# Two-layer graph convolution with residual, then top-one routed expert feed-forward block

A Trainium2 kernel in Tile, and a series of changes to it. Each change is traced through the code, then its result is given.

Edges arrive as 320 columns of 125, and a loop over twenty groups of sixteen columns builds one-hot matrices on VectorE, multiplies them on TensorE and copies the counts on ScalarE into `C[b]`. The generators in `chains` slip other vector work into that loop: `step` advances them, first `first_parts`, which makes the three bfloat16 parts of `h3[0]`, and then `window_parts` for the six window jobs of a layer. A second window pass gives layer two, `add_d` adds the graph output to `x` through `wst`, and tokens are then sorted by expert, gathered, run through two matmuls and scattered. `tc.manual_schedule()` keeps the written order, and Tile derives the semaphores from the accesses in that order. PSUM is shared by tags: `A` and `m` have three slots each, `ph` and `pa` one each.

## The inputs

The reference program's inputs, by name, type and shape:

~~~text
x: float32 [1250, 512]
src: int32 [40000]
dst: int32 [40000]
L0_gnn_W1: float32 [512, 16]
L0_gnn_b1: float32 [16]
L0_gnn_W2: float32 [16, 512]
L0_gnn_b2: float32 [512]
L0_ffn_Wr: float32 [512, 8]
L0_ffn_br: float32 [8]
L0_ffn_W1: float32 [8, 512, 256]
L0_ffn_b1: float32 [8, 256]
L0_ffn_W2: float32 [8, 256, 512]
L0_ffn_b2: float32 [8, 512]
~~~

## The kernel

This version passes the check below.

~~~python
from contextlib import ExitStack
import concourse.bass as bass
import concourse.tile as tile
from concourse import mybir
from concourse.masks import make_identity
from concourse._compat import with_exitstack
F32 = mybir.dt.float32
F32R = mybir.dt.float32r
BF16 = mybir.dt.bfloat16
F16 = mybir.dt.float16
I32 = mybir.dt.int32
AF = mybir.ActivationFunctionType
ALU = mybir.AluOpType
AX = mybir.AxisListType
PSUM = bass.MemoryType.PSUM
DRAM = bass.MemoryType.DRAM
P = 125
NT = 10
N = P * NT
NCH = 320
BLOCKS = [(0, 128, 8), (128, 128, 12), (256, 64, 4)]
SPANS = [(0, 64, 6, 8), (64, 128, 8, 6), (128, 192, 10, 4), (192, 256, 12, 4), (256, 320, 4, 8)]
G = 16
ROFF = [0, 8, 20]
NREL = 24
PADL = 6
BW = 636
D = 512
KD = D // 128
F = 16
NE = 8
H = 256
EPS = 1e-5
LNC = [(0, 500), (500, 1000), (1000, 1250)]
C_R, C_W, C_M = F, F + NE, F + NE + F + 1
NA = C_M + 1
NS = 17
NS0 = 14
KZ = 65
KB = 32 + NE
NX = NA - C_R
DX = D + 2
NW = D + NX
@with_exitstack
def gnn_ffn_kernel(
    ctx: ExitStack,
    tc: tile.TileContext,
    x: bass.AP,
    xT: bass.AP,
    src: bass.AP,
    dst: bass.AP,
    g_w1: bass.AP,
    g_b1: bass.AP,
    g_w2: bass.AP,
    g_b2: bass.AP,
    f_wr: bass.AP,
    f_br: bass.AP,
    f_w1: bass.AP,
    f_b1: bass.AP,
    f_w2: bass.AP,
    f_b2: bass.AP,
    out: bass.AP,
):
    nc = tc.nc
    V = nc.vector
    A = nc.scalar
    MM = nc.tensor.matmul
    ctx.enter_context(tc.manual_schedule())
    ctx.enter_context(nc.allow_low_precision(reason="whole numbers, exact in their types"))
    const = ctx.enter_context(tc.tile_pool(name="const", bufs=1))
    dram = ctx.enter_context(tc.tile_pool(name="dram", bufs=1, space=DRAM))
    res = ctx.enter_context(tc.tile_pool(name="res", bufs=1))
    ps = ctx.enter_context(tc.tile_pool(name="ps", bufs=1, space=PSUM))
    rp = ctx.enter_context(tc.tile_pool(name="rp", bufs=1))
    build = ExitStack()
    Cp = build.enter_context(tc.tile_pool(name="Cp", bufs=1, side="right"))
    wk = build.enter_context(tc.tile_pool(name="wk", bufs=1, side="right"))
    edges = ExitStack()
    ed = edges.enter_context(tc.tile_pool(name="ed", bufs=1, side="right"))
    first = ExitStack()
    xp = first.enter_context(tc.tile_pool(name="xp", bufs=1))
    wtile = const.tile([128, 512], BF16, name="wtile")
    V.memset(wtile, 0.0)
    act0 = const.tile([128, 1], F32, name="act0")
    V.memset(act0, 1.0)
    A.activation(act0, act0, AF.Sqrt)
    def keep_warm(dest, n):
        for _ in range(n):
            MM(dest, wtile[:, :128], wtile[:, :dest.shape[1]], start=True, stop=True)
    pwarm = ps.tile([128, 512], F32, name="pwarm", tag="A", bufs=3)
    keep_warm(pwarm, 11)
    idx = {}
    for name, a in (("src", src), ("dst", dst)):
        idx[name] = const.tile([128, 3, P], I32, name=f"idx_{name}")
        nc.sync.dma_start(idx[name][:, 0:2, :],
                          a[64 * P:].rearrange("(b q p) -> q b p", b=2, p=P))
        nc.sync.dma_start(idx[name][:, 2, :], a[:128 * P].rearrange("(q p) -> q p", p=P))
    wa = const.tile([128, KD, NA], F32, name="wa")
    w17 = xp.tile([F + 1, D], F32, name="w17", tag="junk")
    nc.sync.dma_start(w17[:F], g_w2)
    nc.sync.dma_start(w17[F:], g_b2[None, :])
    nc.sync.dma_start(wa[:, :, :F], g_w1.rearrange("(k p) f -> p k f", p=128))
    nc.sync.dma_start(wa[:, :, C_R:C_W], f_wr.rearrange("(k p) e -> p k e", p=128))
    xs = res.tile([P, NT, D], F32, name="xs")
    xTs = xp.tile([128, KD, N], F32, name="xTs")
    for name, T0, T1 in (("T", 0, 1), ("x", 0, 1), ("T", 1, 2), ("x", 1, 2), ("T", 2, 3), ("x", 2, 5)):
        if name == "x":
            for p0, p1 in ((0, 112), (112, P)):
                nc.sync.dma_start(
                    xs[p0:p1, 2 * T0:2 * T1, :].rearrange("p (T j) d -> p T (j d)", j=2),
                    x.rearrange("(T p j) d -> p T (j d)", j=2, p=P)[p0:p1, T0:T1])
        else:
            n0, n1 = LNC[T0]
            nc.sync.dma_start(xTs[:, :, n0:n1], xT[:, :, n0:n1])
    w1 = res.tile([128, NE, KD, H], F32, name="w1")
    for e in range(NE):
        nc.sync.dma_start(w1[:, e], f_w1[e].rearrange("(k p) h -> p k h", p=128))
    ident = const.tile([128, 128], F32, name="ident")
    make_identity(nc, ident)
    identb = const.tile([128, 128], BF16, name="identb")
    A.copy(identb, ident)
    iota16 = ed.tile([128, 128, G], BF16, name="iota16")
    nc.gpsimd.iota(iota16, pattern=[[1, 128], [0, G]], base=0, channel_multiplier=0,
                   allow_small_or_imprecise_dtypes=True)
    ones512 = ed.tile([128, 128], F32, name="ones512")
    nc.gpsimd.memset(ones512, 1.0 / D)
    nc.gpsimd.memset(wa[:, :, C_M:], 1.0 / D)
    lim = const.tile([128, 3], F32, name="lim")
    nc.gpsimd.memset(lim[:64, 1:2], 9.0)
    nc.gpsimd.memset(lim[64:, 1:2], 11.0)
    nc.gpsimd.memset(lim[:64, 0:1], 5.0)
    nc.gpsimd.memset(lim[64:, 0:1], 7.0)
    nc.gpsimd.memset(lim[:64, 2:3], 3.0)
    nc.gpsimd.memset(lim[64:, 2:3], 8192.0)
    one = const.tile([128, 1], F32, name="one")
    nc.gpsimd.memset(one, 1.0)
    eps = const.tile([128, 1], F32, name="eps")
    nc.gpsimd.memset(eps, EPS)
    onesb = const.tile([128, 128], BF16, name="onesb")
    nc.gpsimd.memset(onesb, 1.0)
    iota_x = ed.tile([128, BW], F16, name="iota_x")
    nc.gpsimd.iota(iota_x, pattern=[[1, BW]], base=-PADL, channel_multiplier=0,
                   allow_small_or_imprecise_dtypes=True)
    iota_row = const.tile([128, 128], F32, name="iota_row")
    nc.gpsimd.iota(iota_row, pattern=[[1, 128]], base=0, channel_multiplier=0,
                   allow_small_or_imprecise_dtypes=True)
    iota_p = const.tile([128, 1], F32, name="iota_p")
    nc.gpsimd.iota(iota_p, pattern=[[0, 1]], base=0, channel_multiplier=1,
                   allow_small_or_imprecise_dtypes=True)
    iota_pi = const.tile([128, 1], I32, name="iota_pi")
    nc.gpsimd.iota(iota_pi, pattern=[[0, 1]], base=0, channel_multiplier=1)
    ta = const.tile([P, NT], F32, name="ta")
    nc.gpsimd.iota(ta.rearrange("p (T j) -> p T j", j=2), pattern=[[250, 5], [1, 2]], base=1,
                   channel_multiplier=2, allow_small_or_imprecise_dtypes=True)
    iota_s = const.tile([P, NS, NT], F32, name="iota_s")
    nc.gpsimd.iota(iota_s, pattern=[[1, NS], [0, NT]], base=0, channel_multiplier=0,
                   allow_small_or_imprecise_dtypes=True)
    gb1 = const.tile([P, F], F32, name="gb1")
    br = const.tile([P, NE], F32, name="br")
    wraw = xp.tile([KZ, NW], F32, name="wraw")
    fbr = xp.tile([KB, H + D], F32, name="fbr")
    nc.gpsimd.memset(wraw[:, :D], 0.0)
    nc.gpsimd.memset(fbr, 0.0)
    def late_loads():
        nc.sync.dma_start(gb1, g_b1[None, :].to_broadcast([P, F]))
        nc.sync.dma_start(br, f_br[None, :].to_broadcast([P, NE]))
        for i in range(3):
            nc.sync.dma_start(wraw[16 * i:16 * i + 16, :D], g_w2)
        for i in (48, 64):
            nc.sync.dma_start(wraw[i:i + 1, :D], g_b2[None, :])
        for i in (0, 32):
            nc.sync.dma_start(fbr[i:i + NE, :H], f_b1)
            nc.sync.dma_start(fbr[i:i + NE, H:], f_b2)
    isb = rp.tile([KB, 1], F32, name="isb")
    isi = rp.tile([KB, 1], I32, name="isi")
    reset = rp.tile([P, NE, NT], BF16, name="reset")
    reset_e = rp.tile([P, NT, NE], BF16, name="reset_e")
    tri = rp.tile([P, 128], BF16, name="tri")
    ones9 = rp.tile([128, NE + 1], F32, name="ones9")
    nti = rp.tile([128, NE + 1], I32, name="nti")
    wst = rp.tile([KZ, NW], F32R, name="wst")
    fb = rp.tile([KB, H + D], F32R, name="fb")
    z = rp.tile([P, NT, KZ], F32, name="z")
    def small_constants():
        V.tensor_scalar(isi, iota_pi[:KB], 31, None, op0=ALU.bitwise_and)
        V.tensor_scalar(tri, iota_row[:P], iota_p[:P], -1.0, op0=ALU.is_le, op1=ALU.mult)
        V.tensor_copy(isb, isi)
        V.memset(reset, 1.0)
        V.memset(reset_e, 1.0)
        V.memset(ones9, 1.0)
        V.memset(nti, 0)
        V.memset(reset[:, :, 0:1], 0.0)
        V.memset(reset_e[:, :, 0:1], 0.0)
        V.memset(z[:, :, 48:KZ], 0.0)
        V.memset(z[:, :, 48:KZ:16], 1.0)
        V.memset(a2[:, :, F:], 1.0)
    def weights_router():
        pwT = ps.tile([128, KD, KZ], F32, name="pwT", tag="m", bufs=3)
        for k in range(KD):
            nc.tensor.transpose(pwT[:, k, :], wraw[:, k * 128:(k + 1) * 128], ident[:KZ, :KZ])
        wT = xp.tile([128, KD, KZ], F32, name="wT")
        A.copy(wT, pwT)
        pwr = ps.tile([KZ, NX], F32, name="pwr", tag="m", bufs=3)
        for k in range(KD):
            MM(pwr, wT[:, k, :], wa[:, k, C_R:], start=(k == 0), stop=(k == KD - 1))
        A.copy(wraw[:, D:], pwr)
    def weights_high():
        A.copy(wst, wraw)
        A.copy(fb, fbr)
    def weights_low():
        for w, raw, r1 in ((wst, wraw, 49), (fb, fbr, KB)):
            V.tensor_sub(w[32:r1], raw[32:r1], w[32:r1].bitcast(F32))
    def split_index(pool, i, name):
        half = pool.tile([128, 3, P], I32, name=f"half_{name}", tag=f"t0{name}")
        V.tensor_scalar(half, i, 1, None, op0=ALU.arith_shift_right)
        q = pool.tile([128, 3, P], I32, name=f"q_{name}", tag=f"t1{name}")
        V.tensor_scalar(q, half, 8389.0, None, op0=ALU.mult)
        par = pool.tile([128, 3, P], I32, name=f"par_{name}")
        V.tensor_scalar(par, i, 1, None, op0=ALU.bitwise_and)
        V.tensor_scalar(q, q, 20, None, op0=ALU.arith_shift_right)
        return half, q, par
    def index_lo(pool, half, q, name):
        lo = pool.tile([128, 3, P], BF16, name=f"lo_{name}")
        V.scalar_tensor_tensor(lo, q, -float(P), half, op0=ALU.mult, op1=ALU.add)
        return lo
    def index_hi(pool, q, par, name):
        hi = pool.tile([128, 3, P], BF16, name=f"hi_{name}")
        V.scalar_tensor_tensor(hi, q, 2.0, par, op0=ALU.mult, op1=ALU.add)
        return hi
    def by_edge(pool, v, name, dt):
        p_ = ps.tile([P, NCH], v.dtype, name=f"pe_{name}", tag="m", bufs=3)
        for b in range(3):
            m0, n, _ = BLOCKS[b]
            nc.tensor.transpose(p_[:, m0:m0 + n], v[:n, b, :],
                                (identb if v.dtype == BF16 else ident)[:n, :n])
        v_ = pool.tile([P, NCH], dt, name=f"e_{name}")
        A.copy(v_, p_)
        return v_
    def bc(v, n=F):
        return v[:, :, None].to_broadcast([P, NT, n])
    phc = res.tile([P, NT, NA], F32, name="phc")
    ss = res.tile([P, NT], F32, name="ss")
    a2 = res.tile([P, NT, F + 1], F32, name="a2")
    x1 = res.tile([P, 2, NT], F32, name="x1")
    r1 = res.tile([P, 2, NT], F32, name="r1")
    sc = res.tile([P, NT], F32, name="sc")
    dinv = r1[:, 0]
    dinv2 = res.tile([P, NT], F32, name="dinv2")
    b1d = res.tile([P, NT, F], F32, name="b1d")
    C = [Cp.tile([128, 10 * W, n], BF16, name=f"C{b}") for b, (m0, n, W) in enumerate(BLOCKS)]
    B = [Cp.tile([n, BW], BF16, name=f"B{b}") for b, (m0, n, W) in enumerate(BLOCKS)]
    cnt = [Cp.tile([n, W // 2, 2], BF16, name=f"cnt{b}") for b, (m0, n, W) in enumerate(BLOCKS)]
    flag = wk.tile([1, 1], I32, name="flag")
    half, q, par = split_index(ed, idx["src"], "f")
    lo = index_lo(ed, half, q, "f")
    e_lo = by_edge(ed, lo, "lo", BF16)
    dmin = ed.tile([128, 3], I32, name="dmin")
    V.tensor_reduce(dmin, idx["dst"], axis=AX.X, op=ALU.min)
    dm2 = ed.tile([128, 3], I32, name="dm2")
    V.tensor_scalar(dm2, dmin, 1, None, op0=ALU.arith_shift_right)
    nd20 = ed.tile([128, 3], F32, name="nd20")
    V.tensor_scalar(nd20, dm2, -20.0, None, op0=ALU.mult)
    hi = index_hi(ed, q, par, "f")
    rel10 = ed.tile([128, 3, P], BF16, name="rel10")
    for b in range(3):
        A.activation(rel10[:, b], idx["dst"][:, b], AF.Identity, scale=10.0, bias=nd20[:, b:b + 1])
    small_constants()
    cb = ed.tile([128, 3, P], BF16, name="cb")
    V.tensor_add(cb, rel10, hi)
    pw = ps.tile([128, KD, F + 1], F32, name="pw", tag="m", bufs=3)
    for k in range(KD):
        nc.tensor.transpose(pw[:, k, :], w17[:, k * 128:(k + 1) * 128], ident[:F + 1, :F + 1])
    keep_warm(pwarm, 10)
    e_cb = by_edge(ed, cb, "cb", BF16)
    A.copy(wa[:, :, C_W:C_M], pw)
    pc = ps.tile([128, C_M], F32, name="pc", tag="m", bufs=3)
    for k in range(KD):
        MM(pc, ones512, wa[:, k, :C_M], start=(k == 0), stop=(k == KD - 1))
    olo = [ed.tile([P, 128, G], BF16, name=f"olo{i}") for i in range(2)]
    ocb = [ed.tile([P, 120, G], BF16, name=f"ocb{i}") for i in range(2)]
    for i in range(2):
        nc.gpsimd.memset(olo[i][:, P:, :], 0.0)
    nc.gpsimd.memset(C[0][:, 60:80, 0:64], 0.0)
    nc.gpsimd.memset(C[1][:, 100:120, 0:64], 0.0)
    late_loads()
    groups = []
    for m0, m1, W, nb in SPANS:
        b = [i for i, (a, n, _) in enumerate(BLOCKS) if a <= m0 < a + n][0]
        groups += [(g, W, nb, b) for g in range(m0, m1, G)]
    chains = []
    def step(n):
        for _ in range(n):
            while chains:
                c = chains.pop(0)
                try:
                    next(c)
                except StopIteration:
                    continue
                chains.insert(min(2, len(chains)), c)
                break
    def onehots(i, n):
        g, W, nb, b = groups[i]
        V.tensor_tensor(olo[i % 2][:, :P, :], e_lo[:, None, g:g + G].to_broadcast([P, P, G]),
                        iota16[:P, :P, :], op=ALU.is_equal)
        step(n)
        V.tensor_tensor(ocb[i % 2][:, :10 * W, :],
                        e_cb[:, None, g:g + G].to_broadcast([P, 10 * W, G]),
                        iota16[:P, :10 * W, :], op=ALU.is_equal)
        step(n)
    def counts(i, warm=0):
        g, W, nb, b = groups[i]
        for s in range(0, G, nb):
            n = min(nb, G - s)
            pb = ps.tile([128, n, 10 * W], F32, name=f"pb{g}_{s}", tag="A", bufs=3)
            if s == 0:
                keep_warm(pb.rearrange("p c n -> p (c n)"), warm)
            for c in range(n):
                MM(pb[:, c, :], olo[i % 2][:, :, s + c], ocb[i % 2][:, :10 * W, s + c],
                   start=True, stop=True)
            mo = g + s - BLOCKS[b][0]
            A.copy(C[b][:, :10 * W, mo:mo + n], pb.rearrange("p c n -> p n c"))
    xw = wk.tile([NA, N], F32, name="xw")
    phs = {}
    nx0 = ed.tile([P, NT], F32, name="nx0")
    for t in range(0, NT, 2):
        nc.gpsimd.tensor_scalar(nx0[:, t:t + 2], xs[:, t:t + 2, 0], -1.0, None, op0=ALU.mult)
    def ln_w1(i):
        c, k = divmod(i, KD)
        n0, n1 = LNC[c]
        if k == 0:
            phs[c] = ps.tile([NA, 512], F32, name=f"ph{c}", tag="ph")
        MM(phs[c][:, :n1 - n0], wa[:, k, :], xTs[:, k, n0:n1], start=(k == 0), stop=(k == KD - 1))
        if k == KD - 1:
            A.copy(xw[:, n0:n1], phs[c][:, :n1 - n0])
    def ln_turn():
        pt = ps.tile([P, NT, NA], F32, name="pt", tag="pa")
        for t in range(NT):
            nc.tensor.transpose(pt[:, t, :], xw[:, t * P:t * P + P], ident[:NA, :NA])
        A.copy(phc, pt)
    junk = xp.tile([P, D], F32, name="junk", tag="junk")
    def ln_square(t):
        A.activation(junk, xs[:, t, :], AF.Square, bias=nx0[:, t:t + 1], accum_out=ss[:, t:t + 1])
    dm2f = ed.tile([128, 3], F32, name="dm2f")
    def count_rel(b, pcnt):
        m0, n, W = BLOCKS[b]
        ohr = ed.tile([P, W, n], BF16, name=f"ohr{b}", tag=("t0f", "ohr", "t1f")[b])
        V.tensor_tensor(
            ohr[:, :W, :n].rearrange("p w (g i) -> p w g i", i=G),
            e_rel[:, m0:m0 + n].rearrange("p (g i) -> p g i", i=G)[:, None].to_broadcast(
                [P, W, n // G, G]),
            iota16[:P, 0:10 * W:10, None, :].to_broadcast([P, W, n // G, G]), op=ALU.is_equal)
        for r in range(W):
            c = ROFF[b] + r
            MM(pcnt[:n, c:c + 1], ohr[:, r, :n], onesb[:P, :1], start=True, stop=True)
        A.copy(cnt[b].rearrange("p r j -> p (r j)"), pcnt[:n, ROFF[b]:ROFF[b] + W])
        V.tensor_scalar(B[b], iota_x[:n], dm2f[:n, b:b + 1], None, op0=ALU.is_equal)
    def window_ops(t):
        for b, (m0, n, W) in enumerate(BLOCKS):
            for r in range(W // 2):
                o = PADL + P * t - r
                yield b, r, B[b][:n, o:o + 128]
    def degree(pdeg, t):
        ops = list(window_ops(t))
        for i, (b, r, lhsT) in enumerate(ops):
            MM(pdeg[:, t, :], lhsT, cnt[b][:, r, :], start=(i == 0), stop=(i == len(ops) - 1))
    h3 = [wk.tile([P, NT, 3, F], BF16, name=f"h3_{i}") for i in range(2)]
    hf = wk.tile([P, NT, F], F32, name="hf")
    rest = wk.tile([P, NT, F], F32, name="rest")
    pa = {}
    JOBS = [(0, 0, 4), (0, 4, 8), (1, 0, 4), (1, 4, 8), (1, 8, 12), (2, 0, 4)]
    def first_parts(pdeg):
        V.tensor_scalar(x1[:, 0], pdeg[:P].rearrange("p t j -> p (t j)"), 1.0, None, op0=ALU.add)
        yield V.tensor_add(dm, phc[:, :, C_M], nx0)
        yield V.tensor_mul(dm, dm, dm)
        yield V.scalar_tensor_tensor(ss, dm, -float(D), ss, op0=ALU.mult, op1=ALU.add)
        V.tensor_scalar(x1[:, 1], ss, 1.0 / D, EPS, op0=ALU.mult, op1=ALU.add)
        yield A.activation(r1, x1, AF.Sqrt)
        yield
        yield V.reciprocal(r1, r1)
        yield V.tensor_mul(sc, r1[:, 0], r1[:, 1])
        V.tensor_mul(h3[0][:, :, 0, :], phc[:, :, :F], bc(sc))
        yield V.tensor_mul(hf, phc[:, :, :F], bc(sc))
        yield V.tensor_sub(rest, hf, h3[0][:, :, 0, :])
        yield V.tensor_copy(h3[0][:, :, 1, :], rest)
        yield V.tensor_sub(h3[0][:, :, 2, :], rest, h3[0][:, :, 1, :])
        yield V.tensor_mul(dinv2, dinv, dinv)
        yield V.tensor_mul(b1d, gb1[:, None, :].to_broadcast([P, NT, F]), bc(dinv))
    def window_sums(layer, q):
        b, r0, r1 = JOBS[q]
        n = BLOCKS[b][1]
        py = ps.tile([128, 10, 3, F], F32, name=f"py{layer}_{q}", tag="m", bufs=3)
        for r in range(r0, r1):
            for h in range(NT):
                MM(py[:n, r - r0].rearrange("p c f -> p (c f)"), C[b][:P, r * 10 + h, :],
                   h3[layer][:, h].rearrange("p c f -> p (c f)"), start=(h == 0),
                   stop=(h == NT - 1))
        return py
    def window_parts(layer, q, py):
        b, r0, r1 = JOBS[q]
        n, nr = BLOCKS[b][1], r1 - r0
        y = wk.tile([128, 4, F], F32, name=f"y{layer}_{q}", tag="y", bufs=4)
        y3 = wk.tile([128, 4, 3, F], BF16, name=f"y3{layer}_{q}", tag="y3", bufs=4)
        yield V.tensor_reduce(y[:n, :nr], py[:n, :nr].rearrange("p r c f -> p r f c"), axis=AX.X,
                              op=ALU.add)
        yield V.tensor_copy(y3[:n, :nr, 0, :], y[:n, :nr])
        yield V.tensor_sub(y[:n, :nr], y[:n, :nr], y3[:n, :nr, 0, :])
        yield V.tensor_copy(y3[:n, :nr, 1, :], y[:n, :nr])
        yield V.tensor_sub(y3[:n, :nr, 2, :], y[:n, :nr], y3[:n, :nr, 1, :])
        combine(layer, q, y3)
    def combine(layer, q, y3):
        b, r0, r1 = JOBS[q]
        n = BLOCKS[b][1]
        if q == 0:
            pa[layer] = ps.tile([128, 5, 2, 3, F], F32, name=f"pa{layer}", tag="pa")
        for r in range(r0, r1, 2):
            for t in range(5):
                o = PADL + P * t - r // 2
                MM(pa[layer][:, t].rearrange("p j c f -> p (j c f)"), B[b][:n, o:o + 128],
                   y3[:n, r - r0:r - r0 + 2].rearrange("p j c f -> p (j c f)"),
                   start=(q == 0 and r == r0 and t == 0), stop=False, skip_group_check=True)
    def loops(layer):
        MM(pa[layer].rearrange("p t j c f -> p (t j c f)"), identb[:P],
           h3[layer].rearrange("p t c f -> p (t c f)"), start=False, stop=True,
           skip_group_check=True)
        V.tensor_reduce(hf, pa[layer][:P].rearrange("p t j c f -> p (t j) f c"), axis=AX.X,
                        op=ALU.add)
    dd = dram.tile([N, DX], F32, name="dd")
    dm = ed.tile([P, NT], F32, name="dm")
    wid = ed.tile([128, 3], F32, name="wid")
    dmax = ed.tile([128, 3], F32, name="dmax")
    e_rel = by_edge(ed, rel10, "rel", BF16)
    sums = {}
    for i in range(len(groups)):
        onehots(i, 1 if i < 15 else 3)
        if i == 0:
            V.tensor_sub(wa[:, :, :C_M], wa[:, :, :C_M],
                         pc[:, None, :].to_broadcast([128, KD, C_M]))
        if i == 7:
            ln_turn()
        counts(i, 1 if 7 <= i else 0)
        if 1 <= i <= 6:
            ln_w1(2 * i - 2)
            ln_w1(2 * i - 1)
        for t in {1: (0,), 2: (1, 2), 3: (3, 4)}.get(i, (i + 1,) if 3 < i <= 8 else ()):
            ln_square(t)
        if i == 1:
            V.tensor_copy(dm2f, dm2)
            V.tensor_reduce(dmax, idx["dst"], axis=AX.X, op=ALU.max)
        if i == 2:
            V.scalar_tensor_tensor(wid, dm2, -2.0, dmax, op0=ALU.mult, op1=ALU.add)
            pcnt = ps.tile([128, NREL], F32, name="pcnt", tag="m", bufs=3)
        if i in (3, 4, 5):
            count_rel(i - 3, pcnt)
        if i == 3:
            V.tensor_tensor(wid, wid, lim, op=ALU.is_gt)
            pv = ps.tile([1, 3], F32, name="pv", tag="m", bufs=3)
            MM(pv, one, wid, start=True, stop=True)
        if i == 5:
            V.tensor_reduce(flag, pv, axis=AX.X, op=ALU.max)
        if i == 6:
            pdeg = ps.tile([128, 5, 2], F32, name="pdeg", tag="m", bufs=3)
            for t in range(5):
                degree(pdeg, t)
        if i == 7:
            chains.append(first_parts(pdeg))
        if i == 9:
            weights_router()
        if i == 10:
            weights_high()
        if i == 12:
            weights_low()
            first.close()
            wp = ctx.enter_context(tc.tile_pool(name="wp", bufs=1, reuse_waits="tile"))
            w2 = wp.tile([128, NE, 2, D], F32R, name="w2")
            for e in range(NE):
                nc.sync.dma_start(w2[:, e].bitcast(F32),
                                  f_w2[e].rearrange("(m p) o -> p m o", p=128))
            nc.sync.dma_start(dd[:, :D], x)
        for q, py in sums.items():
            chains.append(window_parts(0, q, py))
        sums.clear()
        q = {13: 0, 14: 1, 15: 2, 16: 3, 17: 4, 19: 5}.get(i)
        if q is not None:
            sums[q] = window_sums(0, q)
    chains.append(window_parts(0, 5, sums[5]))
    step(99)
    loops(0)
    pwarm = ps.tile([128, 512], F32, name="pwarm1", tag="A", bufs=3)
    keep_warm(pwarm, 13)
    edges.close()
    hp = ctx.enter_context(tc.tile_pool(name="hp", bufs=1, reuse_waits="tile"))
    w2h = hp.tile([128, NE, 2, D], F32R, name="w2h")
    for e in range(0, NE, 2):
        A.activation(w2h[:, e:e + 2], w2[:, e:e + 2].bitcast(F32), AF.Copy, scale=-1.0)
        nc.gpsimd.dma_start(w2[:, e:e + 2].bitcast(F32), w2h[:, e:e + 2].bitcast(F32),
                            accum_op=ALU.add)
    V.tensor_mul(hf, hf, bc(dinv2))
    V.tensor_add(hf, hf, b1d)
    V.tensor_scalar(h3[1][:, :, 0, :], hf, 0.0, None, op0=ALU.max)
    V.scalar_tensor_tensor(rest, hf, 0.0, h3[1][:, :, 0, :], op0=ALU.max, op1=ALU.subtract)
    V.tensor_copy(h3[1][:, :, 1, :], rest)
    V.tensor_sub(h3[1][:, :, 2, :], rest, h3[1][:, :, 1, :])
    for q in range(6):
        chains.append(window_parts(1, q, window_sums(1, q)))
        step(4)
    step(99)
    loops(1)
    V.tensor_mul(a2[:, :, :F], hf, bc(dinv))
    pwarm = ps.tile([128, 512], F32, name="pwarm2", tag="A", bufs=3)
    keep_warm(pwarm, 4)
    def general_path():
        with ExitStack() as gs:
            ga = gs.enter_context(tc.tile_pool(name="ga", bufs=1))
            gw = gs.enter_context(tc.tile_pool(name="gw", bufs=2))
            eg = {}
            for name in ("src", "dst"):
                half, q, par = split_index(ga, idx[name], f"g{name}")
                lo = index_lo(ga, half, q, f"g{name}")
                hi = index_hi(ga, q, par, f"g{name}")
                eg[name] = (by_edge(ga, lo, f"glo{name}", F32),
                            by_edge(ga, hi, f"ghi{name}", F32))
            def onehots(name, m, dt):
                lo, hi = eg[name]
                o = gw.tile([P, P], dt, name=f"o{name}{m}", tag=f"o{name}{dt}")
                V.tensor_scalar(o, iota_row[:P, :P], lo[:, m:m + 1], None, op0=ALU.is_equal)
                oh = gw.tile([P, NT], dt, name=f"oh{name}{m}", tag=f"oh{name}{dt}")
                V.tensor_scalar(oh, iota_row[:P, :NT], hi[:, m:m + 1], None, op0=ALU.is_equal)
                return o, oh
            pdeg = ps.tile([P, NT], F32, name="gpdeg", tag="ph")
            for m in range(NCH):
                o, oh = onehots("dst", m, BF16)
                MM(pdeg, o, oh, start=(m == 0), stop=(m == NCH - 1))
            gd = ga.tile([P, NT], F32, name="gd")
            V.tensor_scalar(gd, pdeg, 1.0, None, op0=ALU.add)
            A.activation(gd, gd, AF.Sqrt)
            V.reciprocal(gd, gd)
            V.tensor_mul(sc, gd, r1[:, 1])
            hs = ga.tile([P, NT, F], F32, name="ghs")
            V.tensor_mul(hs, phc[:, :, :F], bc(sc))
            h3 = ga.tile([P, NT, 3, F], BF16, name="gh3")
            rest = ga.tile([P, NT, F], F32, name="grest")
            for layer in range(2):
                V.tensor_copy(h3[:, :, 0, :], hs)
                V.tensor_sub(rest, hs, h3[:, :, 0, :])
                V.tensor_copy(h3[:, :, 1, :], rest)
                V.tensor_sub(h3[:, :, 2, :], rest, h3[:, :, 1, :])
                acc = ps.tile([P, NT, F], F32, name=f"gacc{layer}", tag="pa")
                for m in range(NCH):
                    o, oh = onehots("src", m, BF16)
                    pT = ps.tile([P, P], BF16, name=f"pT{layer}_{m}", tag="m", bufs=3)
                    nc.tensor.transpose(pT, o, identb[:P, :P])
                    oT = gw.tile([P, P], BF16, name=f"oT{layer}_{m}", tag="oT")
                    A.copy(oT, pT)
                    pg = ps.tile([P, NT, 3 * F], F32, name=f"pg{layer}_{m}", tag="A", bufs=3)
                    MM(pg.rearrange("p t f -> p (t f)"), oT, h3.rearrange("p t c f -> p (t c f)"),
                       start=True, stop=True)
                    pick = gw.tile([P, NT, 3 * F], F32, name=f"pick{layer}_{m}", tag="pick", bufs=1)
                    V.tensor_mul(pick, pg, bc(oh, 3 * F))
                    msg = gw.tile([P, F], F32, name=f"msg{layer}_{m}", tag="msg")
                    V.tensor_reduce(msg, pick.rearrange("p t (c f) -> p f c t", c=3), axis=AX.XY,
                                    op=ALU.add)
                    od, odh = onehots("dst", m, F32)
                    put = gw.tile([P, NT, F], F32, name=f"put{layer}_{m}", tag="put")
                    V.tensor_mul(put, bc(odh), msg[:, None, :].to_broadcast([P, NT, F]))
                    MM(acc.rearrange("p t f -> p (t f)"), od, put.rearrange("p t f -> p (t f)"),
                       start=(m == 0), stop=(m == NCH - 1))
                V.tensor_add(hs, acc, hs)
                V.tensor_mul(hs, hs, bc(gd))
                if layer == 0:
                    V.tensor_add(hs, hs, gb1[:, None, :].to_broadcast([P, NT, F]))
                    V.scalar_tensor_tensor(hs, hs, 0.0, bc(gd), op0=ALU.max, op1=ALU.mult)
            V.tensor_copy(a2[:, :, :F], hs)
    general = nc.values_load(flag[0:1, 0:1], min_val=0, max_val=128)
    build.close()
    with tc.If(general > 0):
        general_path()
    rt = ctx.enter_context(tc.tile_pool(name="rt", bufs=1, reuse_waits="tile"))
    MASK = -4096
    fp = ctx.enter_context(tc.tile_pool(name="fp", bufs=2, reuse_waits="tile"))
    iota_r = rt.tile([P, 128, NT], BF16, name="iota_r")
    nc.gpsimd.iota(iota_r, pattern=[[1, 128], [0, NT]], base=0, channel_multiplier=0,
                   allow_small_or_imprecise_dtypes=True)
    pwarm = ps.tile([128, 512], F32, name="pwarm3", tag="A", bufs=3)
    keep_warm(pwarm, 5)
    V.tensor_scalar(
        z[:, :, :64].rearrange("p t (i f) -> p t i f", f=32)[:, :, :, :F].bitcast(I32),
        a2[:, :, None, :F].to_broadcast([P, NT, 2, F]).bitcast(I32), MASK, None,
        op0=ALU.bitwise_and)
    V.tensor_sub(z[:, :, F:32], a2[:, :, :F], z[:, :, :F])
    zT = rt.tile([KZ, NT, P], F32R, name="zT")
    pax = ps.tile([P, NT, NX], F32, name="pax", tag="pa")
    for t0 in range(0, NT, 4):
        n = min(4, NT - t0)
        pz = ps.tile([KZ, 4, P], F32, name=f"pzT{t0}", tag="m", bufs=3)
        for i in range(n):
            nc.tensor.transpose(pz[:, i, :], z[:, t0 + i, :], ident[:P, :P])
        (V.tensor_copy if t0 == 4 else A.copy)(zT[:, t0:t0 + n, :], pz[:, :n, :])
    def add_d(t, engine):
        po = ps.tile([P, D], F32, name=f"pz{t}", tag="A", bufs=3)
        MM(po, zT[:, t, :], wst[:, :D], start=True, stop=True)
        (A.copy if engine is A else V.tensor_copy)(xs[:, t, :], po)
        if t % 2:
            nc.gpsimd.dma_start(
                dd[125 * (t - 1):125 * (t + 1), :D].rearrange("(p j) d -> p j d", j=2),
                xs[:, t - 1:t + 1, :], accum_op=ALU.add)
    add_d(0, V)
    add_d(1, A)
    for t in range(NT):
        MM(pax[:, t, :], zT[:, t, :], wst[:, D:], start=True, stop=True)
    add_d(2, V)
    add_d(3, A)
    st = rt.tile([P, NT, 2], F32, name="st")
    qf = rt.tile([P, NT, F + 2], F32, name="qf")
    V.tensor_copy(qf[:, :, F + 1], ss)
    V.scalar_tensor_tensor(qf[:, :, :F + 1], phc[:, :, C_W:C_M], 2.0, pax[:, :, NE:NE + F + 1],
                           op0=ALU.mult, op1=ALU.add)
    lg = rt.tile([P, NT, NE], F32, name="lg")
    V.tensor_add(lg, pax[:, :, :NE], phc[:, :, C_R:C_W])
    V.tensor_mul(qf[:, :, :F + 1], qf[:, :, :F + 1], a2)
    V.tensor_add(st[:, :, 0], pax[:, :, NX - 1], phc[:, :, C_M])
    sd = rt.tile([P, NT], F32, name="sd")
    V.tensor_reduce(sd, qf, axis=AX.X, op=ALU.add)
    A.activation(sd, sd, AF.Sqrt, scale=1.0 / D, bias=eps[:P])
    add_d(4, A)
    V.reciprocal(st[:, :, 1], sd)
    for j in range(2):
        nc.sync.dma_start(dd[:, D:].rearrange("(T p j) d -> j p T d", p=P, j=2)[j],
                          st.rearrange("p (T j) d -> j p T d", j=2)[j])
    for t in range(5, NT):
        add_d(t, A)
    bs = rt.tile([P, NT, NE], F32, name="bs")
    V.tensor_mul(bs, br[:, None, :].to_broadcast([P, NT, NE]), bc(sd, NE))
    V.tensor_add(lg, lg, bs)
    best = rt.tile([P, NT], F32, name="best")
    V.tensor_reduce(best, lg, axis=AX.X, op=ALU.max)
    key = rt.tile([P, NT, NE], F32, name="key")
    V.tensor_tensor(key, lg, bc(best, NE), op=ALU.is_equal)
    seen = rt.tile([P, NT, NE], F32, name="seen")
    V.tensor_tensor_scan(seen.rearrange("p t e -> p (t e)"),
                         reset_e.rearrange("p t e -> p (t e)"),
                         key.rearrange("p t e -> p (t e)"), 0.0, op0=ALU.mult, op1=ALU.add)
    mask = rt.tile([P, NE, NT], BF16, name="mask")
    V.scalar_tensor_tensor(mask.rearrange("p e t -> p t e"), seen, 1.0, key, op0=ALU.is_equal,
                           op1=ALU.mult)
    run = rt.tile([P, NE, NT], BF16, name="run")
    V.tensor_tensor_scan(run.rearrange("p e t -> p (e t)"), reset.rearrange("p e t -> p (e t)"),
                         mask.rearrange("p e t -> p (e t)"), 0.0, op0=ALU.mult, op1=ALU.add)
    pn = ps.tile([128, NE], F32, name="pn", tag="m", bufs=3)
    MM(pn, onesb[:P], run[:, :, NT - 1], start=True, stop=True)
    prk = ps.tile([128, NE, NT], F32, name="prk", tag="m", bufs=3)
    MM(prk.rearrange("p e t -> p (e t)"), onesb[:P], run.rearrange("p e t -> p (e t)"),
       start=True, stop=False)
    MM(prk.rearrange("p e t -> p (e t)"), tri, mask.rearrange("p e t -> p (e t)"),
       start=False, stop=True)
    V.tensor_scalar(nti[:, 1:], pn, 63.5, 1.0 / 128, op0=ALU.add, op1=ALU.mult)
    base = rt.tile([128, NE + 1], F32, name="base")
    V.tensor_tensor_scan(base, ones9, nti, 0.0, op0=ALU.mult, op1=ALU.add)
    slot = rt.tile([P, NE, NT], F32, name="slot")
    V.scalar_tensor_tensor(slot, base[:P, :NE, None].to_broadcast([P, NE, NT]), 128.0, prk[:P],
                           op0=ALU.mult, op1=ALU.add)
    ge = rt.tile([128, NS, NE], F32, name="ge")
    V.tensor_tensor(ge, iota_row[:, :NS, None].to_broadcast([128, NS, NE]),
                    base[:, None, 1:].to_broadcast([128, NS, NE]), op=ALU.is_ge)
    V.tensor_mul(slot, slot, mask)
    ej = rt.tile([128, NS], F32, name="ej")
    V.tensor_reduce(ej, ge, axis=AX.X, op=ALU.add)
    sl = rt.tile([P, NT], F32, name="sl")
    V.tensor_reduce(sl, slot.rearrange("p e t -> p t e"), axis=AX.X, op=ALU.add)
    sli = rt.tile([P, NT], I32, name="sli")
    V.tensor_scalar(sli, sl, -63.5, 1.0 / 128, op0=ALU.add, op1=ALU.mult)
    slb = rt.tile([P, NT], BF16, name="slb")
    V.scalar_tensor_tensor(slb, sli, -128.0, sl, op0=ALU.mult, op1=ALU.add)
    oht = rt.tile([P, NS, NT], F32, name="oht")
    V.tensor_tensor(oht, sli[:, None, :].to_broadcast([P, NS, NT]), iota_s, op=ALU.is_equal)
    ohr = rt.tile([P, 128, NT], F16, name="ohr")
    V.tensor_tensor(ohr, slb[:, None, :].to_broadcast([P, 128, NT]), iota_r, op=ALU.is_equal)
    tv = rt.tile([P, NS, NT], F16, name="tv")
    V.tensor_mul(tv, oht, ta[:, None, :].to_broadcast([P, NS, NT]))
    ptk = ps.tile([128, NS], F32, name="ptk", tag="m", bufs=3)
    for t in range(NT):
        MM(ptk, ohr[:, :, t], tv[:, :, t], start=(t == 0), stop=(t == NT - 1))
    pwarm = ps.tile([128, 512], F32, name="pwarm4", tag="A", bufs=3)
    keep_warm(pwarm, 16)
    gix = rt.tile([128, NS], I32, name="gix")
    V.tensor_scalar(gix, ptk, -1.0, 0.0, op0=ALU.add, op1=ALU.max)
    V.tensor_scalar(ej, ej, float(NE - 1), None, op0=ALU.min)
    eji = rt.tile([1, NS + 3], I32, name="eji")
    V.tensor_copy(eji[:, :NS], ej[0:1])
    V.tensor_copy(eji[:, NS:NS + 1], base[0:1, NE:])
    bsel = rt.tile([KB, NS, 128], F32R, name="bsel")
    bs0 = rt.tile([KB, NS], F32, name="bs0")
    V.tensor_scalar(bs0, ej[:KB], isb, None, op0=ALU.is_equal)
    A.copy(bsel, bs0[:, :, None].to_broadcast([KB, NS, 128]))
    emp = rt.tile([128, NS], F32, name="emp")
    V.tensor_scalar(emp, ptk, 0.0, 8192.0, op0=ALU.is_equal, op1=ALU.mult)
    six = rt.tile([128, NS], I32, name="six")
    V.scalar_tensor_tensor(six, ptk, -1.0, emp, op0=ALU.add, op1=ALU.add)
    scatters = []
    S = {}
    def gather(j):
        S["xg", j] = fp.tile([128, DX], F32, name=f"xg{j}", tag="xg", bufs=6)
        nc.gpsimd.indirect_dma_start(
            out=S["xg", j], out_offset=None, in_=dd,
            in_offset=bass.IndirectOffsetOnAxis(ap=gix[:, j:j + 1], axis=0))
    def norm(j):
        xg = S["xg", j]
        S["xn", j] = fp.tile([128, D], F32, name=f"xn{j}", tag="xn", bufs=3)
        V.tensor_scalar(S["xn", j], xg[:, :D], xg[:, D:D + 1], xg[:, D + 1:], op0=ALU.subtract,
                        op1=ALU.mult)
    def turn_x(j):
        pt = ps.tile([128, KD, 128], F32, name=f"pt{j}", tag="A", bufs=3)
        for k in range(KD):
            nc.tensor.transpose(pt[:, k, :], S["xn", j][:, k * 128:(k + 1) * 128], ident)
        S["xnT", j] = fp.tile([128, KD, 128], F32, name=f"xnT{j}", tag="xnT")
        A.copy(S["xnT", j], pt)
    def layer1(j):
        S["e", j] = e = nc.tensor.value_load(eji[0:1, j:j + 1], min_val=0, max_val=NE - 1)
        p1 = ps.tile([128, H], F32, name=f"p1{j}", tag="m", bufs=3)
        MM(p1, bsel[:, j, :], fb[:, :H], start=True, stop=False)
        for k in range(KD):
            MM(p1, S["xnT", j][:, k, :], w1[:, bass.ds(e, 1), k, :], start=False,
               stop=(k == KD - 1))
        S["h", j] = fp.tile([128, H], F32, name=f"h{j}", tag="h")
        A.activation(S["h", j], p1, AF.Relu)
    def turn_h(j):
        p_ = ps.tile([128, 2, 128], F32, name=f"ph{j}", tag="m", bufs=3)
        for m in range(2):
            nc.tensor.transpose(p_[:, m, :], S["h", j][:, m * 128:(m + 1) * 128], ident)
        S["hT", j] = hT = fp.tile([128, 3, 2, 128], F32R, name=f"hT{j}", tag="hT")
        A.copy(hT[:, 0], p_)
        A.activation(hT[:, 1], p_, AF.Copy, scale=-1.0)
        V.tensor_sub(hT[:, 2], hT[:, 0].bitcast(F32), p_)
    def layer2(j):
        p2 = ps.tile([128, D], F32, name=f"p2{j}", tag="A", bufs=3)
        MM(p2, bsel[:, j, :], fb[:, H:], start=True, stop=False)
        hT = S["hT", j]
        for m in range(2):
            for i, w in ((0, w2), (1, w2h), (2, w2h)):
                MM(p2, hT[:, i, m, :], w[:, bass.ds(S["e", j], 1), m, :], start=False,
                   stop=(m == 1 and i == 2))
        ot = fp.tile([128, D], F32, name=f"ot{j}", tag="ot", bufs=3)
        V.tensor_add(ot, S["xg", j][:, :D], p2)
        s_ = nc.gpsimd.indirect_dma_start(
            out=out, out_offset=bass.IndirectOffsetOnAxis(ap=six[:, j:j + 1], axis=0),
            in_=ot, in_offset=None, bounds_check=N - 1, oob_is_err=False)
        for o in scatters:
            tc.declare_no_dep(s_.ins, o.ins, reason="rows of other tokens")
        scatters.append(s_)
    def ffn(j0, j1):
        def on(f, j):
            if j0 <= j < j1:
                f(j)
        for j in range(j0 - 4, j1):
            on(gather, j + 4)
            on(norm, j + 3)
            on(turn_x, j + 2)
            on(turn_h, j)
            on(layer1, j + 1)
            on(layer2, j)
    ffn(0, NS0)
    more = nc.values_load(eji[0:1, NS:NS + 1], min_val=0, max_val=NS)
    with tc.If(more > NS0):
        ffn(NS0, NS)
_INS = [
    "x", "xT", "src", "dst", "L0_gnn_W1", "L0_gnn_b1", "L0_gnn_W2", "L0_gnn_b2", "L0_ffn_Wr",
    "L0_ffn_br", "L0_ffn_W1", "L0_ffn_b1", "L0_ffn_W2", "L0_ffn_b2",
]
def kernel(**inputs):
    import numpy as np
    import concourse.bacc as bacc
    from concourse.bass_utils import run_bass_kernel_spmd
    nc = bacc.Bacc("TRN2", target_bir_lowering=False, num_devices=1)
    x = np.asarray(inputs["x"]).reshape(5, P, 2, KD, 128)
    inputs = dict(inputs, xT=x.transpose(4, 3, 0, 2, 1).reshape(128, KD, NT * P))
    arrays, args = {}, []
    for name in _INS:
        a = np.ascontiguousarray(inputs[name])
        arrays[f"in_{name}"] = a
        args.append(nc.dram_tensor(f"in_{name}", a.shape, mybir.dt.from_np(a.dtype),
                                   kind="ExternalInput").ap())
    out = nc.dram_tensor("out", (N, D), F32, kind="ExternalOutput").ap()
    with tile.TileContext(nc) as tc:
        gnn_ffn_kernel(tc, *args, out)
    r = run_bass_kernel_spmd(nc, [arrays], core_ids=[0])
    return r.results[0]["out"]
~~~

## The check

Each version is built for the chip and then run in the instruction-level simulator with its race detector on. The run must end, and the outputs must be finite and agree with the reference within bounds. A version can fail by a data race (a PSUM bank conflict among them), a semaphore race, a deadlock, NaN or inf, wrong values, a read of memory that it has not written, or a refusal by the build. The simulator fills memory that was never written with NaN and refuses most reads of bytes that still belong to an earlier tile. Tile gives a tile its slot at its first write; tiles of one tag take their slots in the order in which the code first writes them, while other ready work may be reordered; a deadlock over slots is found when the kernel is built.

## Change 1, to the kernel above

~~~diff
--- before.py
+++ after.py
@@ -204,12 +204,10 @@
         for k in range(KD):
             MM(pwr, wT[:, k, :], wa[:, k, C_R:], start=(k == 0), stop=(k == KD - 1))
         A.copy(wraw[:, D:], pwr)
-    def weights_high():
-        A.copy(wst, wraw)
-        A.copy(fb, fbr)
-    def weights_low():
-        for w, raw, r1 in ((wst, wraw, 49), (fb, fbr, KB)):
-            V.tensor_sub(w[32:r1], raw[32:r1], w[32:r1].bitcast(F32))
+    def weights_parts():
+        for w, raw, r0, r1 in ((wst, wraw, 32, 49), (fb, fbr, 32, KB)):
+            A.copy(w, raw)
+            V.tensor_sub(w[r0:r1], raw[r0:r1], w[r0:r1].bitcast(F32))
     def split_index(pool, i, name):
         half = pool.tile([128, 3, P], I32, name=f"half_{name}", tag=f"t0{name}")
         V.tensor_scalar(half, i, 1, None, op0=ALU.arith_shift_right)
@@ -270,7 +268,6 @@
     pw = ps.tile([128, KD, F + 1], F32, name="pw", tag="m", bufs=3)
     for k in range(KD):
         nc.tensor.transpose(pw[:, k, :], w17[:, k * 128:(k + 1) * 128], ident[:F + 1, :F + 1])
-    keep_warm(pwarm, 10)
     e_cb = by_edge(ed, cb, "cb", BF16)
     A.copy(wa[:, :, C_W:C_M], pw)
     pc = ps.tile([128, C_M], F32, name="pc", tag="m", bufs=3)
@@ -428,16 +425,12 @@
     dm = ed.tile([P, NT], F32, name="dm")
     wid = ed.tile([128, 3], F32, name="wid")
     dmax = ed.tile([128, 3], F32, name="dmax")
-    e_rel = by_edge(ed, rel10, "rel", BF16)
-    sums = {}
     for i in range(len(groups)):
-        onehots(i, 1 if i < 15 else 3)
+        onehots(i, 1 if i < 14 else 3)
         if i == 0:
             V.tensor_sub(wa[:, :, :C_M], wa[:, :, :C_M],
                          pc[:, None, :].to_broadcast([128, KD, C_M]))
-        if i == 7:
-            ln_turn()
-        counts(i, 1 if 7 <= i else 0)
+        counts(i)
         if 1 <= i <= 6:
             ln_w1(2 * i - 2)
             ln_w1(2 * i - 1)
@@ -447,6 +440,7 @@
             V.tensor_copy(dm2f, dm2)
             V.tensor_reduce(dmax, idx["dst"], axis=AX.X, op=ALU.max)
         if i == 2:
+            e_rel = by_edge(ed, rel10, "rel", BF16)
             V.scalar_tensor_tensor(wid, dm2, -2.0, dmax, op0=ALU.mult, op1=ALU.add)
             pcnt = ps.tile([128, NREL], F32, name="pcnt", tag="m", bufs=3)
         if i in (3, 4, 5):
@@ -457,18 +451,19 @@
             MM(pv, one, wid, start=True, stop=True)
         if i == 5:
             V.tensor_reduce(flag, pv, axis=AX.X, op=ALU.max)
+        if i == 7:
+            ln_turn()
         if i == 6:
             pdeg = ps.tile([128, 5, 2], F32, name="pdeg", tag="m", bufs=3)
             for t in range(5):
                 degree(pdeg, t)
-        if i == 7:
+        if i == 8:
             chains.append(first_parts(pdeg))
         if i == 9:
             weights_router()
         if i == 10:
-            weights_high()
+            weights_parts()
         if i == 12:
-            weights_low()
             first.close()
             wp = ctx.enter_context(tc.tile_pool(name="wp", bufs=1, reuse_waits="tile"))
             w2 = wp.tile([128, NE, 2, D], F32R, name="w2")
@@ -476,13 +471,8 @@
                 nc.sync.dma_start(w2[:, e].bitcast(F32),
                                   f_w2[e].rearrange("(m p) o -> p m o", p=128))
             nc.sync.dma_start(dd[:, :D], x)
-        for q, py in sums.items():
-            chains.append(window_parts(0, q, py))
-        sums.clear()
-        q = {13: 0, 14: 1, 15: 2, 16: 3, 17: 4, 19: 5}.get(i)
-        if q is not None:
-            sums[q] = window_sums(0, q)
-    chains.append(window_parts(0, 5, sums[5]))
+        if 14 <= i:
+            chains.append(window_parts(0, i - 14, window_sums(0, i - 14)))
     step(99)
     loops(0)
     pwarm = ps.tile([128, 512], F32, name="pwarm1", tag="A", bufs=3)
~~~

The change merges the weight split into `weights_parts`, drops some warm-up matmuls, moves `e_rel`, `ln_turn` and `first_parts` later, and runs each first-layer window job from `i == 14`. Two things are to be checked: whether `first_parts` has written all of `h3[0]` before `window_sums(0, 0)` reads it, and whether every tile of PSUM tag `m` finds a slot whose earlier readers are already issued.

`first_parts` issues part 2 of `h3[0]` at its 11th `next` and has 13 yields. Appended after `onehots(8)`, it gets two steps in each of `onehots(9)` to `onehots(13)`, ten in all, and six more in `onehots(14)`, where n is now 3. `window_sums(0, 0)` stands at the end of `i == 14`, so all three parts precede it. Its inputs are ready too: `ln_turn` writes `phc` at `i == 7`, after the last `ln_w1` at 6.

Tag `m` has three slots, and its tiles are first written in this order: `pe_lo`, `pw`, `pe_cb`, `pc`, `pe_rel`, `pcnt`, `pv`, `pdeg`, `pwT`, `pwr`, then six `py`. Each finds a slot if the tile three places back, and every one before it, has had its last reader. For `pcnt` and `pv` at `i == 3` the tiles three places back are `pe_cb`, copied before the loop, and `pc`, read at 0. For `pdeg` it is `pe_rel`, copied at 2. For `pwT` and `pwr` they are `pcnt` and `pv`, last read at 5. For the first `py` it is `pdeg`, read in `onehots(9)`; for the next two they are `pwT` and `pwr`, copied at 9.

A later `py` is reduced in the next iteration's `onehots`, before the third `py` after it. Jobs 0 and 1 read `C[0]`, filled by `counts(7)`; jobs 2 to 4 read `C[1]` from 16 on, after `counts(15)`; job 5 reads `C[2]` at 19, after `counts(19)`. `weights_parts` reads `xp` at 10, before `first.close()` at 12.

Verdict: it passes the check.

Result: the version passed the check.

## Change 2, to the kernel above

~~~diff
--- before.py
+++ after.py
@@ -476,13 +476,8 @@
                 nc.sync.dma_start(w2[:, e].bitcast(F32),
                                   f_w2[e].rearrange("(m p) o -> p m o", p=128))
             nc.sync.dma_start(dd[:, :D], x)
-        for q, py in sums.items():
-            chains.append(window_parts(0, q, py))
-        sums.clear()
-        q = {13: 0, 14: 1, 15: 2, 16: 3, 17: 4, 19: 5}.get(i)
-        if q is not None:
-            sums[q] = window_sums(0, q)
-    chains.append(window_parts(0, 5, sums[5]))
+        if 14 <= i:
+            chains.append(window_parts(0, i - 14, window_sums(0, i - 14)))
     step(99)
     loops(0)
     pwarm = ps.tile([128, 512], F32, name="pwarm1", tag="A", bufs=3)
~~~

The change drops the deferred `sums` schedule and, from `i == 14`, issues `window_sums(0, i - 14)` and appends its `window_parts` in the same iteration. Two things are to be checked: whether each `C[b]` is fully written by `counts` before the `window_sums` job that reads it, and whether all of `h3[0]` is written by `first_parts` before the job at `i == 14`.

`SPANS` makes twenty groups: 0 to 7 fill `C[0]`, 8 to 15 fill `C[1]`, 16 to 19 fill `C[2]`. Jobs 0 and 1 read `C[0]` at `i == 14` and 15, after `counts(7)`. Jobs 2, 3 and 4 read `C[1]` at 16, 17 and 18, after `counts(15)`. Job 5 reads `C[2]` at 19, and `counts(19)` stands earlier in that iteration. The planes that narrower spans leave out, 60 to 79 and 100 to 119 of the first 64 columns, are zeroed by `nc.gpsimd.memset` before the loop. Every read has its writers in front of it.

`first_parts` is appended after `onehots(7)` and takes two steps per iteration. Part 2 of `h3[0]` is its 11th step, in `onehots(13)`, one iteration before job 0.

From `i == 15` each `onehots` gives six steps. A `window_parts` chain has four yields and ends in `combine` on the fifth step, so each of jobs 0 to 4 finishes in the next iteration, and job 0, whose first matmul starts the `pa` group, combines first. `py3` therefore finds `py0` already reduced at 15. `step(99)` finishes job 5 before `loops(0)`.

Verdict: it passes the check.

Result: the version passed the check.

## Change 3, to the kernel above

~~~diff
--- before.py
+++ after.py
@@ -500,6 +500,7 @@
     V.scalar_tensor_tensor(rest, hf, 0.0, h3[1][:, :, 0, :], op0=ALU.max, op1=ALU.subtract)
     V.tensor_copy(h3[1][:, :, 1, :], rest)
     V.tensor_sub(h3[1][:, :, 2, :], rest, h3[1][:, :, 1, :])
+    weights_low()
     for q in range(6):
         chains.append(window_parts(1, q, window_sums(1, q)))
         step(4)
~~~

The change adds a second call of `weights_low()` just before the second layer's window loop and keeps the call at `i == 12`. Two things are to be checked: whether rows `32:r1` of `wst` and `fb` hold the low parts of the weights after both calls, and whether `wraw` and `fbr` still own their bytes when the second call reads them.

`weights_high` leaves the rounded weights, the high parts, in `wst` and `fb`. `V.tensor_sub(w[32:r1], raw[32:r1], w[32:r1].bitcast(F32))` writes over its own second operand. At `i == 12` it turns rows `32:r1` into raw minus high, the low parts. At the added call `w` holds those low parts, so the same line stores raw minus low, which is the high part again. Rows 32 to 48 of `wst` and 32 to 39 of `fb` no longer hold low parts.

`wraw` and `fbr` lie in `xp`, closed at `i == 12`, and `w2` is then allocated from `wp` and loaded. Tile makes a release depend on all accessors of the tile, the added reads included, so the loads of `w2` wait and the raw operand is intact.

All matmuls that read `wst` and `fb` come later. `z` holds the high part of `a2` in columns 0 to 15 and 32 to 47, and 1.0 in columns 48 and 64. `add_d` therefore adds the `g_w2` product and `g_b2` about twice, the router columns are doubled likewise, and `bsel` picks rows e and 32 + e of `fb`, doubling both expert biases. The output is wrong.

Verdict: it gives wrong values.

Result: the version gave wrong values.

~~~text
output 0 (1250, 512): relative error 2.179e-01 (under 2e-2 is asked for); farthest at (0, 377): 3.7993521690368652 for 1.8230600357055664
~~~
